# A change to a kernel

A Trainium2 kernel in Tile. Each change is traced through the code before it is run; then its result is given, and at the end why.

## The inputs

The reference program's inputs, by name, type and shape:

~~~text
x: float32 [8, 512, 256]
ctx_1024: float32 [8, 64, 256]
mask_BxSxS2_ik1: int32 [8, 512, 64]
L0_attn_W_q: float32 [256, 256]
L0_attn_W_k: float32 [256, 256]
L0_attn_W_v: float32 [256, 256]
L0_attn_W_o: float32 [256, 256]
L0_attn_W_down_kv: float32 [256, 64]
L0_attn_W_up_k: float32 [64, 256]
L0_attn_W_up_v: float32 [64, 256]
L0_ffn_W_exp: float32 [256, 1024]
L0_ffn_b_exp: float32 [1024]
L0_ffn_up_weights: float32 [10, 512, 2, 2]
L0_ffn_up_bias: float32 [1024]
L0_ffn_down_weights: float32 [10, 512, 2, 2]
L0_ffn_W_con: float32 [1024, 256]
L0_ffn_b_con: float32 [256]
L0_ffn_down_bias: float32 [256]
L1_attn_wq: float32 [1024, 256]
L1_attn_w_kv_down: float32 [128, 256]
L1_attn_w_k_up: float32 [1024, 128]
L1_attn_w_v_up: float32 [1024, 128]
L1_attn_wo: float32 [256, 1024]
L1_xattn_Wq1: float32 [256, 512]
L1_xattn_Wk1: float32 [256, 512]
L1_xattn_Wv1: float32 [256, 512]
L1_xattn_Wk2: float32 [256, 512]
L1_xattn_Wv2: float32 [256, 512]
L1_xattn_Wo: float32 [512, 256]
L1_xattn_bo: float32 [256]
L1_ffn_gamma: float32 [256]
L1_ffn_beta: float32 [256]
L1_ffn_router_w: float32 [8, 256]
L1_ffn_W1: float32 [8, 256, 1024]
L1_ffn_W2: float32 [8, 1024, 256]
~~~

## The kernel

This version passes the check below. Parts that the changes do not touch are left out, as marked.

~~~python
from contextlib import ExitStack, contextmanager
from functools import partial
import numpy as np
import concourse.bass as bass
import concourse.tile as tile
from concourse import mybir
from concourse._compat import with_exitstack
from concourse.masks import make_identity
F32 = mybir.dt.float32
I32 = mybir.dt.int32
AF = mybir.ActivationFunctionType
ALU = mybir.AluOpType
AX = mybir.AxisListType
PSUM = bass.MemoryType.PSUM
P = 128
S = 512
D = 256
S2 = 64
NT = S // P
KC = D // P
NEG = -1.0e30
LN_EPS = 1e-5
PE = mybir.EngineType.PE
SLOT = 2048
TILES = 2
def _pipeline(units, stages, later=None, pieces=1):
    units = list(units)
    stages = [s if isinstance(s, tuple) else (k, s) for k, s in enumerate(stages)]
    for step in range(len(units) + max(k for k, _ in stages)):
        for k, stage in stages:
            if 0 <= step - k < len(units):
                stage(*units[step - k])
        for _ in range(pieces):
            if later:
                later.pop(0)()
    while later:
        later.pop(0)()
@with_exitstack
def decoder_kernel(ctx: ExitStack, tc: tile.TileContext, a: dict, out: bass.AP):
    nc = tc.nc
    NB = a["x"].shape[0]
    NE = a["mo_w1"].shape[0]
    REGION = NB * S
    ETILES = REGION // P
    DOUBLES, SINGLES = 2 * REGION // (TILES * P), NE - 1
    EARLY = 2 * (REGION - S) // (TILES * P) - (NE - 1)
    ROW = D + NE + 1
    pe, act, dve, pool, sp = nc.tensor, nc.scalar, nc.vector, nc.gpsimd, nc.sync
    const = ctx.enter_context(tc.tile_pool(name="const", bufs=1))
    ring = ctx.enter_context(tc.tile_pool(name="ring", bufs=8))
    work = ctx.enter_context(tc.tile_pool(name="work", bufs=2))
    pp = {}
    @contextmanager
    def psum(name, s, t, o):
        pool_of = partial(tc.tile_pool, space=PSUM, reuse_waits="tile")
        with (
            pool_of(name=f"ps_s{name}", bufs=s) as pp["s"],
            pool_of(name=f"ps_t{name}", bufs=t) as pp["t"],
            pool_of(name=f"ps_o{name}", bufs=o) as pp["o"],
        ):
            pp["one"] = o == 1
            yield
    def phase(name):
        return tc.tile_pool(name=name, bufs=2, side="right", reuse_waits="tile")
    def slot(name):
        return ring.tile([P, SLOT], F32, tag="slot", name=name)
    def s_tile(name):
        return pp["s"].tile([P, 2, 512], F32, tag="s", name=name)
    def t_tile(name):
        return pp["t"].tile([P, 4, P], F32, tag="t", name=name)
    def o_tile(name):
        return pp["o"].tile([P, 512], F32, tag="o", name=name)
    def u_tile(name):
        return t_tile(name).rearrange("p i n -> p (i n)") if pp["one"] else o_tile(name)
    n_evac = [0]
    def evac(dst, src):
        n_evac[0] += 1
        if n_evac[0] % 2:
            dve.tensor_copy(dst, src)
        else:
            act.copy(dst, src)
    ident = const.tile([P, P], F32, name="ident")
    make_identity(nc, ident)
    mhalf = const.tile([P, NT], F32, name="mhalf")
    pool.memset(mhalf, -0.5)
    one = const.tile([1, 1], F32, name="one")
    pool.memset(one, 1.0)
    row16 = const.tile([P, 4], F32, name="row16")
# ... lines 89 to 92 left out
    aug = const.tile([P, 1], F32, name="aug")
    dve.tensor_reduce(aug, row16, AX.X, ALU.add)
    noaug = const.tile([P, 1], F32, name="noaug")
    dve.tensor_scalar(noaug, aug, -1.0, 1.0, ALU.mult, ALU.add)
    xs = [const.tile([P, NT, D], F32, name=f"x{b}") for b in range(NB)]
    def load_x(b):
        sp.dma_start(out=xs[b], in_=a["x"][b].rearrange("(i p) d -> p i d", p=P))
    load_x(0)
    def rows(w):
        return w.rearrange("(c p) n -> p c n", p=P)
# ... lines 103 to 106 left out
    wlat = w0[:, 1152:1280].rearrange("p (c n) -> p c n", c=KC)
    wupk = w0[0:64, 1280:1792]
    wupv = w0[0:64, 1792:2048]
    w1 = slot("w1")
    wq0 = w1[:, 0:1024].rearrange("p (c n) -> p c n", c=KC)
    fall, rise = w1[:, 1024:1536], w1[:, 1536:2048]
    wo0 = const.tile([P, KC, D], F32, name="wo0")
# ... lines 114 to 116 left out
    sp.dma_start(out=wdown, in_=rows(a["l0_wdown"]))
    sp.dma_start(out=wq0, in_=rows(a["l0_wq"]))
    sp.dma_start(out=wupk, in_=a["l0_wupk"])
    sp.dma_start(out=wupv, in_=a["l0_wupv"])
    sp.dma_start(out=fall, in_=a["decay"][0].partition_broadcast(P))
    sp.dma_start(out=rise, in_=a["decay"][S - 1].partition_broadcast(P))
    dve.tensor_scalar(rise, rise, float(np.exp(0.01 * (S - 1))), None, ALU.mult)
    for t in (fall, rise):
        dve.tensor_scalar(t, t, noaug, aug, ALU.mult, ALU.add)
    sp.dma_start(out=decay, in_=a["decay"].rearrange("(i p) n -> p i n", p=P))
    sp.dma_start(out=wo0, in_=rows(a["l0_wo"]))
    for b in range(1, NB):
        load_x(b)
    wup = slot("wup").rearrange("p (c n) -> p c n", c=KC)
# ... lines 131 to 133 left out
    upb = const.tile([P, 8], F32, name="upb")
    sp.dma_start(out=upb, in_=a["ff_upb"].rearrange("(c p) -> p c", p=P))
    dnb = const.tile([P, D], F32, name="dnb")
    dnb2 = work.tile([P, D], F32, tag="r", name="dnb2", bufs=1)
# ... lines 138 to 140 left out
    bo1 = const.tile([P, D], F32, name="bo1")
    sp.dma_start(out=bo1, in_=a["xa_bo"].partition_broadcast(P))
    ctxT = const.tile([P, KC, NB * S2], F32, name="ctxT")
    sp.dma_start(out=ctxT, in_=rows(a["ctxT"]))
    small = const.tile([P, 16], F32, name="small")
    sp.dma_start(out=small, in_=a["small"])
    hmask, rev = small[:, 0:8], small[:, 8:16]
    def transposed(dst, src, width=D):
        for c in range(width // P):
            t = t_tile("tT")
            for i in range(NT):
                pe.transpose(t[:, i, :], src[:, i, c * P : (c + 1) * P], ident)
            evac(dst[:, c, :], t.rearrange("p i n -> p (i n)"))
    def x_transposed(b):
        xT = work.tile([P, KC, S], F32, tag="xT", name="xT")
        transposed(xT, xs[b])
        return xT
    def normed(dst, r, on_act=False, then=None):
        st = work.tile([P, NT, 6], F32, tag="st", name="st")
        mv = work.tile([P, NT, 2], F32, tag="mv", name="mv")
        ve = work.tile([P, NT], F32, tag="ve", name="ve")
        rs = work.tile([P, NT], F32, tag="rs", name="rs")
# ... lines 163 to 167 left out
        def scaling(held=lambda instruction: instruction):
            if on_act:
                dve.scalar_tensor_tensor(ve, mv[:, :, 0], -1.0, rs, ALU.mult, ALU.mult)
            for i in range(NT):
                if on_act:
                    held(
                        act.activation(dst[:, i, :], r[:, i, :], AF.Identity, bias=ve[:, i : i + 1], scale=rs[:, i : i + 1])
                    )
                    continue
                dve.tensor_scalar(
                    dst[:, i, :], r[:, i, :], mv[:, i, 0:1], rs[:, i : i + 1], ALU.subtract, ALU.mult
                )
        if then is None:
            scaling()
        else:
            then.append(scaling)
    def r_tile():
        return work.tile([P, NT, D], F32, tag="r", name="r", bufs=1)
    def project_and_norm(b, lhs, w, n, plus, later=None):
        r = r_tile()
        def piece(i2):
            o = u_tile("o_out").rearrange("p (i n) -> p i n", i=2)
            for j in range(2):
                i = 2 * i2 + j
                for c in range(n):
                    pe.matmul(
                        o[:, j, :],
                        lhsT=lhs[:, c, i * P : (i + 1) * P],
                        rhs=w[:, c, :],
                        start=(c == 0),
                        stop=(c == n - 1),
                    )
            dve.tensor_tensor(r[:, 2 * i2 : 2 * i2 + 2, :], o, plus[:, 2 * i2 : 2 * i2 + 2, :], ALU.add)
            if i2 == NT // 2 - 1:
                normed(xs[b], r)
        for i2 in range(NT // 2):
            if later is None:
                piece(i2)
            else:
                later.append(partial(piece, i2))
    def p_tile(n=S, bufs=3):
        return ph.tile([P, 2, n], F32, tag="p", name="p", bufs=bufs)
    def pt_tile(bufs=2):
        return ph.tile([P, 2, NT, P], F32, tag="pt", name="pt", bufs=bufs)
    def col(name, n):
        return work.tile([P, n], F32, tag=name, name=name, bufs=4)
    def masked_softmax(s, p, m, n, scale, sums, at):
        nm = col("nm", 2)
        for j in range(2):
            dve.tensor_tensor_reduce(
# ... lines 218 to 226 left out
        for j in range(2):
            act.activation(
                p[:, j, 0:n], p[:, j, 0:n], AF.Exp,
                bias=nm[:, j : j + 1], scale=-1.0, accum_out=sums[:, at + j : at + j + 1],
            )
    def probs_transposed(p, pt, n):
        for j in range(2):
            t = t_tile("tP")
            for k in range(n):
                pe.transpose(t[:, k, :], p[:, j, k * P : (k + 1) * P], ident)
            evac(pt[j], t[:, 0:n, :])
    def butterfly_ops(bfly, bias_row, ahead=4):
        def in_turn(*operands):
            tc.keep_in_program_order(pool.tensor_tensor(*operands))
        def coef(name, k, at, rows_):
            w = bfly.tile([P, 512], F32, tag="coef", name="coef", bufs=ahead + 1)
            sp.dma_start(out=w[0:rows_], in_=a[name][k, at].partition_broadcast(rows_))
            return w
        def stage(name, k, ys, cross):
            stride = 2**k
            nb = 512 // stride
            to_a, to_b = cross
            for y, rows_, n in ys:
                v = y.rearrange("p c (k two s) -> p c k two s", two=2, s=stride)
                va, vb = [[v[:, c, :, j, :] for c in range(n)] for j in range(2)]
                def temp(name):
                    t = bfly.tile([P, KC, 512], F32, tag=name, name=name, bufs=1)
                    return [t[0:rows_, c].rearrange("p (k s) -> p k s", s=stride) for c in range(n)]
                def scaled_by(dst, src, w, rows_=rows_):
                    in_turn(dst, src, w[0:rows_].rearrange("p (k s) -> p k s", s=stride), ALU.mult)
                t1, t2 = temp("bt1"), temp("bt2")
                for at, dst, src in ((to_a, t1, vb), (to_b, t2, va), (0, va, va), (3, vb, vb)):
                    for c in range(n):
                        yield partial(coef, name, k, at, rows_) if c == 0 else None, partial(scaled_by, dst[c], src[c]), True
                    if at in (0, 3):
                        for c in range(n):
                            yield None, partial(in_turn, src[c], src[c], (t1 if at == 0 else t2)[c], ALU.add), False
        def stages():
            row = bias_row.unsqueeze(1)
            for k in range(10):
                yield from stage("ff_upw", k, ((wup, P, KC), (row, 1, 1)), (1, 2))
            for k in reversed(range(10)):
                yield from stage("ff_dnw", k, ((wdnT, P, KC),), (2, 1))
        waiting, coefs, last = [], 0, None
        for fetch, run, mult in stages():
            waiting.append((fetch and fetch(), run, mult))
            coefs += fetch is not None
            while coefs == ahead:
                w, run, mult = waiting.pop(0)
                if w is not None:
                    last, coefs = w, coefs - 1
                run(*([last] if mult else []))
                yield
        for w, run, mult in waiting:
            last = w if w is not None else last
            run(*([last] if mult else []))
            yield
    live = {}
    def qk_tiles():
        q = ph.tile([P, S], F32, tag="q", name="q")
        k = ph.tile([P, S], F32, tag="k", name="k")
        return q, k
    def l0_prepare(b):
        def turn(c):
            if c == 0:
                live["xT", b] = work.tile([P, KC, S], F32, tag="xT", name="xT")
            t = t_tile("tT")
            for i in range(NT):
                pe.transpose(t[:, i, :], xs[b][:, i, c * P : (c + 1) * P], ident)
            act.copy(live["xT", b][:, c, :], t.rearrange("p i n -> p (i n)"))
        def latent():
            xT = live["xT", b]
            latT = work.tile([P, S], F32, tag="lat", name="lat")
            o = t_tile("o_lat").rearrange("p i n -> p (i n)")
            for k in range(KC):
                pe.matmul(o[0:64, :], lhsT=wlat[:, k, :], rhs=xT[:, k, :], start=(k == 0), stop=(k == KC - 1))
            act.copy(latT[0:64, :], o[0:64, :])
            live["lat", b] = latT
        def values():
            latT = live["lat", b]
            v = vaug[b % 2]
            s = s_tile("s_v")
            for t in range(NT):
                pe.matmul(
                    s[:, t // 2, (t % 2) * D : (t % 2 + 1) * D],
                    lhsT=latT[0:64, t * P : (t + 1) * P],
                    rhs=wupv,
                    start=True,
                    stop=True,
                )
            act.copy(
                v[:, :, 0:272].rearrange("p i (h n) -> p i h n", n=17)[:, :, :, 0:16],
                s.rearrange("p j (i h n) -> p (j i) h n", i=2, n=16),
            )
        return [partial(turn, 0), partial(turn, 1), latent, values]
    def l0_project(b, g):
        xT, latT = live["xT", b], live["lat", b]
        q, k = qk_tiles()
        s = s_tile("s_qk")
        for c in range(KC):
            pe.matmul(s[:, 0, :], lhsT=wq0[:, c, g * P : (g + 1) * P], rhs=xT[:, c, :], start=(c == 0), stop=(c == KC - 1))
        pe.matmul(s[:, 1, :], lhsT=wupk[:, g * P : (g + 1) * P], rhs=latT[0:64, :], start=True, stop=True)
        act.copy(q, s[:, 0, :])
        act.activation(k, s[:, 1, :], AF.Identity, bias=aug)
        live["qk", b, g] = q, k
        live["mx", b, g] = col("mx", 16).rearrange("p (i j) -> p i j", i=NT)
        live["diag", b, g] = diags[g % 2]
    def l0_maxima(b, g, i):
        q, k = live["qk", b, g]
        mx = live["mx", b, g]
        unread = col("unread", 4)
        for pair in range(2):
            s = s_tile("s_sc")
            for j in range(2):
                h = 32 * (2 * pair + j)
                pe.matmul(
                    s[:, j, :], lhsT=q[h : h + 32, i * P : (i + 1) * P], rhs=k[h : h + 32, :], start=True, stop=True
                )
            for j in range(2):
                h = 2 * pair + j
                dve.tensor_tensor_reduce(
                    out=scored[:, h, :],
                    in0=s[:, j, :],
                    in1=decay[:, i, :],
                    scale=1.0,
                    scalar=-3.0e38,
                    op0=ALU.mult,
                    op1=ALU.max,
                    accum_out=mx[:, i, h : h + 1],
                )
        for h in range(4):
            dve.tensor_scalar(
                live["diag", b, g][:, i, h, :],
                scored[:, h, i * P : (i + 1) * P],
                mx[:, i, h : h + 1],
                None,
                ALU.subtract,
                ALU.add,
                accum_out=unread[:, h : h + 1],
            )
    def l0_shift(b, g):
        q, k = live.pop(("qk", b, g))
        mx = live.pop(("mx", b, g))
        dve.tensor_reduce(
            mneg.rearrange("p i (j r) -> p i j r", r=32)[:, :, :, 16], mx.unsqueeze(3), AX.X, ALU.max, negate=True
        )
        t = t_tile("tM")
        for i in range(NT):
            pe.transpose(t[:, i, :], mneg[:, i, :], ident)
        dve.tensor_tensor(q, q, t.rearrange("p i n -> p (i n)"), ALU.add)
        made = []
        for name, x, tab in (("kr", k, rise), ("kf", k, fall), ("qf", q, fall), ("qr", q, rise)):
            t = ph.tile([P, S], F32, tag=name, name=name)
            pool.tensor_tensor(t, x, tab, ALU.mult)
            made.append(t)
        live["st", b, g] = made
    def l0_probs(b, g, kt):
        kr, kf, qf, qr = live["st", b, g]
        diag = live["diag", b, g]
        keys = slice(kt * P, (kt + 1) * P)
        s2 = [s_tile("s_st") for _ in range(2)]
        heads = [(s2[h // 2][:, h % 2, :], h, slice(32 * h, 32 * h + 32)) for h in range(4)]
        if kt > 0:
            for s, h, r in heads:
                pe.matmul(s[:, 0 : kt * P], lhsT=kf[r, keys], rhs=qr[r, 0 : kt * P], start=True, stop=True)
        if kt < NT - 1:
            for s, h, r in heads:
                pe.matmul(s[:, (kt + 1) * P : S], lhsT=kr[r, keys], rhs=qf[r, (kt + 1) * P : S], start=True, stop=True)
        for s, h, r in heads:
            pe.transpose(s[:, keys], diag[:, kt, h, :], ident)
        pts = []
        for s in s2:
            pt = ph.tile([P, 2, S], F32, tag="pt", name="pt", bufs=3)
            tc.keep_in_program_order(act.activation(pt, s, AF.Exp, scale=1.0 / 16.0))
            pts.append(pt)
        live["pt", b, g, kt] = pts
    def l0_values(b, g, kt):
        pts = live.pop(("pt", b, g, kt))
        if kt == 0:
            live["o", b, g] = o_tile("o_pv")
        v, o = vaug[b % 2], live["o", b, g]
        for h in range(4):
            n = (4 * g + h) * 17
            pe.matmul(
                o[32 * h : 32 * h + 32, :],
                lhsT=v[:, kt, n : n + 32],
                rhs=pts[h // 2][:, h % 2, :],
                start=(kt == 0),
                stop=(kt == NT - 1),
            )
        if kt == NT - 1:
            oT = ph.tile([P, S], F32, tag="oT", name="oT", bufs=1)
            act.copy(oT, live.pop(("o", b, g)))
            live["oT", b, g] = oT
            del live["st", b, g], live["diag", b, g]
    def l0_finish(b, g):
        if g == 0:
            live["att", b] = work.tile([P, NT, D], F32, tag="att", name="att")
        oT, att = live.pop(("oT", b, g)), live["att", b]
        t = t_tile("tO")
        for i in range(NT):
            pe.transpose(t[:, i, :], oT[:, i * P : (i + 1) * P], ident)
        t = t.rearrange("p i (h n) -> p i h n", n=32)
        rsum = col("rsum", 16).rearrange("p (i h) -> p i h", i=NT)
        dve.reciprocal(rsum, t[:, :, :, 16])
        dve.tensor_tensor(
            att[:, :, g * 64 : (g + 1) * 64].rearrange("p i (h n) -> p i h n", h=4),
            t[:, :, :, 0:16],
            rsum.unsqueeze(3).to_broadcast([P, NT, 4, 16]),
            ALU.mult,
        )
    def l0_output(b):
        aT = ph.tile([P, KC, S], F32, tag="aT", name="aT", bufs=1)
        r = r_tile()
        def turn(c):
            t = t_tile("tT")
            for i in range(NT):
                pe.transpose(t[:, i, :], live["att", b][:, i, c * P : (c + 1) * P], ident)
            act.copy(aT[:, c, :], t.rearrange("p i n -> p (i n)"))
        def product(i2):
            o = t_tile("o_out").rearrange("p (j i) n -> p j (i n)", j=2)
            for j in range(2):
                i = 2 * i2 + j
                for c in range(KC):
                    pe.matmul(
                        o[:, j, :], lhsT=aT[:, c, i * P : (i + 1) * P], rhs=wo0[:, c, :], start=(c == 0), stop=(c == KC - 1)
                    )
            dve.tensor_tensor(r[:, 2 * i2 : 2 * i2 + 2, :], o, xs[b][:, 2 * i2 : 2 * i2 + 2, :], ALU.add)
            if i2 == 1:
                normed(xs[b], r, on_act=True, then=scalings)
        return [partial(turn, 0), partial(turn, 1), partial(product, 0), partial(product, 1)]
    with tc.tile_pool(name="bfly", bufs=1, side="right") as bfly, phase("l0_self") as ph, psum("a", 3, 1, 1):
        vaug = [ph.tile([P, NT, 288], F32, name=f"vaug{n}", bufs=1) for n in range(2)]
        mneg = ph.tile([P, NT, P], F32, name="mneg", bufs=1)
        pool.memset(mneg, 0.0)
        for n in range(2):
            pool.memset(vaug[n], 1.0)
        scored = slot("scored").rearrange("p (h n) -> p h n", h=4)
        diags = [slot(f"diag{i}").rearrange("p (i h n) -> p i h n", i=NT, h=4) for i in range(2)]
        bias_row = bfly.tile([1, 1024], F32, name="bias_row")
        sp.dma_start(out=bias_row, in_=a["ff_bexp"].rearrange("(o n) -> o n", o=1))
        butterfly = butterfly_ops(bfly, bias_row)
        units = [(b, g) for b in range(NB) for g in range(4)]
        later, scalings = [], []
        with tc.manual_schedule(engines={PE}):
            turn0, turn1, latent, values = l0_prepare(0)
            turn0()
            turn1()
            dve.tensor_tensor(wkT, wkT, wvT, ALU.add)
            o = o_tile("o_wlat")
            for c in range(KC):
                for k in range(KC):
                    pe.matmul(
                        o[:, c * 64 : (c + 1) * 64],
                        lhsT=wkT[:, k, c * P : (c + 1) * P],
                        rhs=wdown[:, k, :],
                        start=(k == 0),
                        stop=(k == KC - 1),
                    )
            act.copy(wlat.rearrange("p c n -> p (c n)"), o[:, 0 : KC * 64])
            latent()
            l0_project(*units[0])
            between = [values, partial(l0_project, *units[1])]
            for i in range(NT):
                l0_maxima(*units[0], i)
                if between:
                    between.pop(0)()
            l0_shift(*units[0])
            l0_project(*units[2])
            for i in range(2):
                l0_maxima(*units[1], i)
        for n, (b, g) in enumerate(units):
            maxima = [(*units[n + 2], i) for i in range(NT)] if n + 2 < len(units) else []
            if n == 0:
                maxima = [(*units[1], i) for i in range(2, NT)] + maxima
            if g == 0 and b + 1 < NB:
                later.extend(l0_prepare(b + 1))
            for kt in range(NT):
                l0_probs(b, g, kt)
                if kt:
                    l0_values(b, g, kt - 1)
                elif n:
                    l0_values(*units[n - 1], NT - 1)
                for _ in range(-(-len(maxima) // (NT - kt))):
                    l0_maxima(*maxima.pop(0))
                if kt == 1 and n + 1 < len(units):
                    l0_shift(*units[n + 1])
                if kt == 1:
                    if scalings:
                        scalings.pop(0)(tc.keep_in_program_order)
                elif kt == 2:
                    if n:
                        l0_finish(*units[n - 1])
                        if g == 0:
                            later.extend(l0_output(b - 1))
                else:
                    if kt and n + 3 < len(units):
                        l0_project(*units[n + 3])
                    if later:
                        later.pop(0)()
                for _ in range(3 - kt % 2):
                    next(butterfly, None)
        l0_values(*units[-1], NT - 1)
        l0_finish(*units[-1])
        later.extend(l0_output(NB - 1))
        for piece in later:
            piece()
        for scaling in scalings:
            scaling()
        for _ in butterfly:
            pass
        o = o_tile("o_bias")
        for f in range(8):
            pe.matmul(o[:, f : f + 1], lhsT=bias_row[0:1, f * P : (f + 1) * P], rhs=one, start=True, stop=True)
        dve.tensor_tensor(upb, o[:, 0:8], upb, ALU.add)
    banks = ExitStack()
    banks.enter_context(psum("b", 2, 2, 2))
    wqT = slot("wqT").rearrange("p (c n) -> p c n", c=KC)
    turned = slot("turned").rearrange("p (two j n) -> p two j n", two=2, j=2)
    kd_ku = slot("kd_ku")
    wkdT = kd_ku[:, 0:256].rearrange("p (c n) -> p c n", c=KC)
    wkuT = kd_ku[:, 256:1280]
    wvuT = slot("vu")[:, 0:1024]
    woT1 = slot("woT1").rearrange("p (c n) -> p c n", c=8)
    tabs = slot("tabs")
    cs = tabs[:, 0:1024].rearrange("p (t n) -> p t n", t=2)
    causal = tabs[:, 1024:1536]
    def weights_of_layer_1():
        sp.dma_start(out=wqT, in_=rows(a["at_wqT"]))
        sp.dma_start(out=wkdT, in_=rows(a["at_wkdT"]))
        sp.dma_start(out=wkuT, in_=a["at_wkuT"])
        sp.dma_start(out=wvuT, in_=a["at_wvuT"])
        sp.dma_start(out=cs[:, 0, :], in_=a["rope"][0])
        for h in range(0, P, 32):
            sp.dma_start(out=cs[h : h + 32, 1, :], in_=a["rope"][1][h ^ 32 : (h ^ 32) + 32, :])
        sp.dma_start(out=causal, in_=a["causal"])
        sp.dma_start(out=woT1, in_=rows(a["at_woT"]))
    def nothing(*_):
        pass
    def l0x_pre(b, i):
        if i:
            return
        xT = x_transposed(b)
        bd = ph.tile([P, KC, 8, S2], F32, tag="bd", name="bd")
        for c in range(KC):
# ... lines 572 to 577 left out
        mi = ph.tile([P, NT, S2], I32, tag="mi", name="mi")
        sp.dma_start(out=mi, in_=a["mask"][b].rearrange("(i p) k -> p i k", p=P))
        bias = ph.tile([P, NT, S2], F32, tag="bias", name="bias")
        dve.tensor_scalar(bias, mi, 1.0, 1.0e9, ALU.subtract, ALU.mult)
        live["xT", b], live["bd", b], live["bias", b] = xT, bd, bias
    def l0x_scores(b, i):
        xT, bd, bias = live["xT", b], live["bd", b], live["bias", b]
        s = s_tile("s_xs")
        for c in range(KC):
            pe.matmul(
                s[:, c, :],
                lhsT=xT[:, c, i * P : (i + 1) * P],
                rhs=bd[:, c].rearrange("p h k -> p (h k)"),
                start=True,
                stop=True,
            )
        p = p_tile().rearrange("p j n -> p (j n)")[:, 0:1024].rearrange("p (h k) -> p h k", h=16)
        mx, sums = col("mx16", 16), col("sums16", 16)
        dve.scalar_tensor_tensor(
            p,
            s.rearrange("p c (h k) -> p (c h) k", k=S2),
            0.25,
            bias[:, i, :].unsqueeze(1).to_broadcast([P, 16, S2]),
            ALU.mult,
            ALU.add,
        )
        dve.tensor_reduce(mx, p, AX.X, ALU.max)
        dve.tensor_tensor(p, p, mx.unsqueeze(2).to_broadcast([P, 16, S2]), ALU.subtract)
        act.activation(p, p, AF.Exp)
        dve.tensor_reduce(sums, p, AX.X, ALU.add)
        live["p", b, i] = p, sums
    def l0x_transposes(b, i):
        p, sums = live.pop(("p", b, i))
        pf = p.rearrange("p h k -> p (h k)")
        pt = pt_tile().rearrange("p j k n -> p (j k) n")
        for c in range(2):
            t = t_tile("tP")
            for h in range(4):
                pe.transpose(t[:, h, :], pf[:, (4 * c + h) * P : (4 * c + h + 1) * P], ident)
            evac(pt[:, 4 * c : 4 * c + 4, :], t)
        live["pt", b, i] = pt, sums
    def l0x_values(b, i):
        pt, sums = live.pop(("pt", b, i))
        o = o_tile("o_xpv")
        for h in range(8):
            pe.matmul(o[:, h * 32 : (h + 1) * 32], lhsT=pt[:, h, :], rhs=v2[:, b, h, :], start=True, stop=True)
        rsum = col("rsum16", 16)
        dve.reciprocal(rsum, sums)
        if i == 0:
            live["r", b] = ph.tile([P, NT, D], F32, tag="rx", name="rx", bufs=1)
# ... lines 628 to 635 left out
        if i == NT - 1:
            normed(xs[b], r)
            behind.extend(([nothing] if b == 0 else []) + [nothing] + ffn(b))
    behind = []
    def big_tile(name, bufs=1):
        return ph.tile([P, 8, S], F32, tag="big", name=name, bufs=bufs)
    def ffn(b):
        def start():
            live["xT", b] = x_transposed(b)
        def up(f2):
            xT = live["xT", b]
            s = s_tile("s_h")
            for j in range(2):
                f = 2 * f2 + j
                for c in range(KC):
                    pe.matmul(
                        s[:, j, :],
                        lhsT=wup[:, c, f * P : (f + 1) * P],
                        rhs=xT[:, c, :],
                        start=(c == 0),
                        stop=(c == KC - 1),
                    )
            g = ph.tile([P, 2, S], F32, tag="g", name="g", bufs=6)
            for j in range(2):
                f = 2 * f2 + j
                act.activation(g[:, j, :], s[:, j, :], AF.Gelu, bias=upb[:, f : f + 1])
            live["g", b, f2] = g
        def down(i2):
            if i2 == 0:
                xb = work.tile([P, NT, D], F32, tag="att", name="xb")
# ... lines 666 to 680 left out
            if i2 == NT // 2 - 1:
                normed(xs[b], r)
        return [start] + [partial(up, f2) for f2 in range(4)] + [partial(down, i2) for i2 in range(2)]
    with phase("l0_context_ffn") as ph:
        v2 = ph.tile([P, NB, 8, 32], F32, tag="v2", name="v2", bufs=1)
        pool.memset(v2, 0.0)
        for b in range(NB):
            for j in range(2):
                sp.dma_start(
# ... lines 690 to 693 left out
        wdn = ph.tile([P, 8, D], F32, tag="wdn", name="wdn", bufs=1)
        for f in range(0, 8, 2):
            t = t_tile("tW")
            for j in range(4):
                pe.transpose(t[:, j, :], wdnT[:, j % 2, (f + j // 2) * P : (f + j // 2 + 1) * P], ident)
            evac(wdn[:, f : f + 2, :].rearrange("p f n -> p (f n)"), t.rearrange("p j n -> p (j n)"))
        _pipeline(
            [(b, i) for b in range(NB) for i in range(NT)],
            [l0x_pre, l0x_scores, l0x_transposes, l0x_values],
            behind,
            pieces=2,
        )
    def big_tile(name, bufs=1):
        return ph.tile([P, 8, S], F32, tag="big", name=name, bufs=bufs)
    dram = ctx.enter_context(tc.tile_pool(name="dram", bufs=1, space=bass.MemoryType.DRAM))
    rows_in = dram.tile([NE * REGION, ROW], F32, name="rows_in")
    total = dram.tile([NB * S + P, D], F32, name="total")
    keep = ctx.enter_context(tc.tile_pool(name="routing", bufs=1))
    inumbers = keep.tile([P, NB * NT + NE], I32, name="inumbers")
    numbers = keep.tile([P, NB * NT + NE], F32, name="numbers")
    tokens_at = keep.tile([P, NB * NT + 1], F32, name="tokens_at")
    pool.iota(inumbers[:, 0 : NB * NT + 1], pattern=[[P, NB * NT + 1]], base=0, channel_multiplier=1)
    dve.tensor_copy(tokens_at, inumbers[:, 0 : NB * NT + 1])
    zero = keep.tile([P, ROW], F32, name="zero")
    pool.memset(zero, 0.0)
    dve.tensor_copy(zero[:, D + NE : D + NE + 1], tokens_at[:, NB * NT : NB * NT + 1])
    fills = rows_in.rearrange("(n r p) d -> n p r d", p=P, r=NT)
    for n in range(NE * REGION // (NT * P)):
# ... lines 722 to 724 left out
    def l1_prepare(b, c):
        cols = slice(c * P, (c + 1) * P)
        def turn():
            live["xT", b] = x_transposed(b)
        def latent():
            xT = live["xT", b]
            latT = work.tile([P, S], F32, tag="lat", name="lat")
            o = u_tile("o_lat")
            for k in range(KC):
                pe.matmul(o, lhsT=wkdT[:, k, :], rhs=xT[:, k, :], start=(k == 0), stop=(k == KC - 1))
            evac(latT, o)
            live["lat", b] = latT
        def q_and_k():
            xT, latT = live["xT", b], live["lat", b]
            s = s_tile("s_q")
            for kc in range(KC):
                pe.matmul(s[:, 0, :], lhsT=wqT[:, kc, cols], rhs=xT[:, kc, :], start=(kc == 0), stop=(kc == KC - 1))
            pe.matmul(s[:, 1, :], lhsT=wkuT[:, cols], rhs=latT, start=True, stop=True)
            qk = ph.tile([P, 2, S], F32, tag="qk", name="qk", bufs=3)
            other = turned[:, c % 2]
            dve.tensor_tensor(qk, s, cs[:, 0, :].unsqueeze(1).to_broadcast([P, 2, S]), ALU.mult)
            dve.tensor_tensor(other, s, cs[:, 1, :].unsqueeze(1).to_broadcast([P, 2, S]), ALU.mult)
            for h in range(0, P, 32):
                g = h ^ 32
                pool.dma_start(out=qk[h : h + 32], in_=other[g : g + 32], accum_op=ALU.add)
            live["qk", b, c] = qk
        def v():
            latT = live["lat", b]
            t = t_tile("t_v")
            for j in range(NT):
                pe.matmul(t[:, j, :], lhsT=latT[:, j * P : (j + 1) * P], rhs=wvuT[:, cols], start=True, stop=True)
            v = ph.tile([P, NT, P], F32, tag="vc", name="vc", bufs=3)
            act.copy(v, t)
            qk = live.pop(("qk", b, c))
            live["qkv", b, c] = qk[:, 0, :], qk[:, 1, :], v
        return ([turn, latent] if c == 0 else []) + [q_and_k, v]
    units = [(b, c) for b in range(NB) for c in range(8)]
    pieces_of = {u: l1_prepare(*u) for u in units}
    GROUPS = ((0, 1), (2,), (3,))
    def scaled(p, sums, n):
        rsum = col("rsum", 4)
        dve.reciprocal(rsum[:, 0:2], sums[:, 0:2])
        for j in range(2):
            dve.tensor_scalar(p[:, j, 0:n], p[:, j, 0:n], rsum[:, j : j + 1], None, ALU.mult)
    put_off = []
    def l1_scores(b, c, m):
        q, k, _ = live["qkv", b, c]
        s = s_tile("s_sc")
        width = sum(i + 1 for i in GROUPS[m]) * P
        p = ph.tile([P, 2, width], F32, tag=f"p{m}", name="p")
        sums = col("sums", 4)
        at = 0
        for i in GROUPS[m]:
            n = (i + 1) * P
            for j in range(2):
                h = 64 * j
                pe.matmul(
                    s[:, j, at : at + n],
                    lhsT=q[h : h + 64, i * P : (i + 1) * P],
                    rhs=k[h : h + 64, 0:n],
                    start=True,
                    stop=True,
                )
            at += n
        at = 0
        for g, i in enumerate(GROUPS[m]):
            n = (i + 1) * P
            masked_softmax(
# ... lines 793 to 797 left out
    def l1_blocks(m):
        ats = [sum(j + 1 for j in GROUPS[m] if j < i) for i in GROUPS[m]]
        return [
            [(i, at + k) for i, at in zip(GROUPS[m], ats) if k <= i] for k in range(GROUPS[m][-1] + 1)
        ]
    def l1_transposes(b, c, m):
        p = live.pop(("p", b, c, m))
        pt = pt_tile(bufs=3)
        order = [at for block in l1_blocks(m) for _, at in block]
        for j in range(2):
            t = t_tile("tP")
            for n, at in enumerate(order):
                pe.transpose(t[:, n, :], p[:, j, at * P : (at + 1) * P], ident)
            act.copy(pt[:, j, 0 : len(order), :], t[:, 0 : len(order), :])
        live["pt", b, c, m] = pt
    def out_done(b, c, o, w, n, plus, then=None):
        if c == 0:
            live["aT", b] = big_tile("aT")
        aT = live["aT", b]
        evac(aT[:, c, :], o)
        if c == n - 1:
            project_and_norm(b, aT, w, n, plus(), put_off)
            if then:
                then(b)
    def l1_values(b, c):
        _, _, v = live.pop(("qkv", b, c))
        o = o_tile("o_pv")
        for m in BEHIND:
            pt = live.pop(("pt", b, c, m))
            n = 0
            for k, block in enumerate(l1_blocks(m)):
                cols = slice(block[0][0] * P, (block[-1][0] + 1) * P)
                for j in range(2):
                    pe.matmul(
                        o[64 * j : 64 * (j + 1), cols],
                        lhsT=v[:, k, 64 * j : 64 * (j + 1)],
                        rhs=pt[:, j, n : n + len(block), :].rearrange("p k n -> p (k n)"),
                        start=(k == 0),
                        stop=(k == GROUPS[m][-1]),
                    )
                n += len(block)
        out_done(b, c, o, woT1, 8, lambda: xs[b])
    BEHIND = (1, 2, 0)
    with phase("l1_self") as ph, tc.manual_schedule(engines={PE}):
        for u, what in ((0, 0), (0, 0), (0, 0), (0, 0), (1, 0)):
            pieces_of[units[u]].pop(what)()
        for at in range(len(units) + 1):
            this = units[at] if at < len(units) else None
            before = units[at - 1] if at else None
            if this:
                b, c = this
                shared = pieces_of[b + 1, 0] if c == 5 and b + 1 < NB else []
                l1_scores(*this, 1)
                l1_scores(*this, 2)
                if shared:
                    shared.pop(0)()
                if at + 1 < len(units):
                    pieces_of[units[at + 1]].pop()()
# ... lines 856 to 882 left out
    HALF = (S + S2) // 2
# ... lines 884 to 896 left out
    def l1x_context_values(b):
        o = u_tile("o_v2")
        for kc in range(KC):
            pe.matmul(o, lhsT=ctxT[:, kc, b * S2 : (b + 2) * S2], rhs=wv2[:, kc, :], start=(kc == 0), stop=(kc == KC - 1))
        vx = [ph.tile([P, S], F32, tag=f"vx{n}", name="vx") for n in range(2)]
        evac(vx[0], o)
        for n in range(2):
            sp.dma_start(out=vx[1][S2 * n : S2 * (n + 1)], in_=vx[0][S2 * (1 - n) : S2 * (2 - n)])
        live["vx", b], live["vx", b + 1] = vx, vx[::-1]
    def l1x_share(b):
        live["xT", b] = x_transposed(b)
    def l1x_project(b, c, what):
        xT = live["xT", b]
        cols = slice(c * P, (c + 1) * P)
        if what == 0:
            q = ph.tile([P, S], F32, tag="q", name="q")
            live["qk", b, c] = q, ph.tile([P, S + 2 * S2], F32, tag="k", name="k")
# ... lines 914 to 935 left out
        v = ph.tile([P, NT, P], F32, tag="vc", name="vc", bufs=3)
        act.copy(v, t)
        live["qkv", b, c] = *live.pop(("qk", b, c)), v
    def l1x_ahead(b, c, i):
        nb, nc_ = (b, c + 1) if c < 3 else (b + 1, 0)
        if i != 1:
            if nb < NB:
                l1x_project(nb, nc_, {0: 0, 2: 1, 3: 2}[i])
        elif b + 1 < NB:
            if c == 1 and b % 2:
                l1x_context_values(b + 1)
            elif c == 2:
                l1x_share(b + 1)
    def l1x_scores(b, c, i):
        q, k, _ = live["qkv", b, c]
# ... lines 951 to 968 left out
    def l1x_transposes(b, c, i):
        p = live.pop(("p", b, c, i)).rearrange("p j n -> p (j n)")
        if i == 0:
            live["pt", b, c] = pts[c % 2], ph.tile([P, S], F32, tag="pt2", name="pt2")
# ... lines 973 to 981 left out
    def l1x_values(b, c, k):
# ... lines 983 to 986 left out
        _, _, v = live["qkv", b, c]
# ... lines 988 to 998 left out
        def plus():
            xb = work.tile([P, NT, D], F32, tag="att", name="xb")
            pool.tensor_tensor(xb, xs[b], bo1.unsqueeze(1).to_broadcast([P, NT, D]), ALU.add)
            return xb
        out_done(b, c, o, wo1, 4, plus, routed)
    gb = keep.tile([P, 2, KC], F32, name="gb")
    sp.dma_start(out=gb[:, 0, :], in_=a["mo_gamma"].rearrange("(c p) -> p c", p=P))
    sp.dma_start(out=gb[:, 1, :], in_=a["mo_beta"].rearrange("(c p) -> p c", p=P))
    rw = keep.tile([P, KC, NE], F32, name="rw")
    sp.dma_start(out=rw, in_=rows(a["mo_rwT"]))
    ones = keep.tile([P, P], F32, name="ones")
    under = keep.tile([P, P], F32, name="under")
# ... lines 1011 to 1014 left out
    steps = keep.tile([P, ETILES], F32, name="steps")
    region = keep.tile([P, NE], F32, name="region")
    count = keep.tile([P, NE], F32, name="count")
# ... lines 1018 to 1023 left out
    def e_tile(name):
        return work.tile([P, NT, NE], F32, tag=name, name=name, bufs=1)
    def e_col(name):
        return work.tile([P, NT], F32, tag=name, name=name, bufs=1)
    def over_e(c):
        return c.unsqueeze(2).to_broadcast([P, NT, NE])
    def over_i(c):
        return c.unsqueeze(1).to_broadcast([P, NT, NE])
    def route_norm(b):
        z = keep.tile([P, NT, ROW], F32, tag="zr", name="z")
        normed(z[:, :, 0:D], xs[b])
        dve.tensor_scalar(xs[b], xs[b], 2.0, None, ALU.mult)
        sp.dma_start(out=total[b * S : (b + 1) * S, :].rearrange("(i p) d -> p i d", p=P), in_=xs[b])
        live["z", b] = z
    def route_transposes(b):
        z = live["z", b]
        xnT = work.tile([P, KC, S], F32, tag="xT", name="xnT")
# ... lines 1041 to 1072 left out
    def greatest(pick, left):
        top, hit = e_col("top"), e_tile("hit")
        dve.tensor_reduce(top, left, AX.X, ALU.max)
        dve.tensor_tensor(hit, left, over_e(top), ALU.is_equal)
        dve.tensor_tensor(hit, hit, over_i(rev), ALU.mult)
        dve.tensor_reduce(top, hit, AX.X, ALU.max)
        dve.tensor_tensor(pick, over_i(rev), over_e(top), ALU.is_equal)
        return pick
    def route_picks(b):
# ... lines 1082 to 1086 left out
        picked = work.tile([P, NT + 1, NE], F32, tag="both", name="both", bufs=1)
        pool.memset(picked[:, NT, :], 0.0)
        both, z = picked[:, 0:NT, :], live["z", b]
# ... lines 1090 to 1093 left out
    def route_places(b):
        picks, picked = live.pop(("picks", b))
        o = u_tile("o_rank")
        tiles = picked.rearrange("p i e -> p (i e)")
# ... lines 1098 to 1106 left out
        for k in range(2):
            dve.tensor_tensor(hit, picks[k], rank, ALU.mult)
            dve.tensor_reduce(place, hit, AX.X, ALU.add)
            row = work.tile([P, NT], I32, tag=f"irow{k}", name="irow", bufs=2)
# ... lines 1111 to 1118 left out
    tables = ctx.enter_context(tc.tile_pool(name="tables", bufs=1))
    def e_vec(name):
        return tables.tile([P, NE], F32, name=name)
    def passed(dst, c, less, every, op):
        at = steps[:, 0 : ETILES : every]
        n = ETILES // every
        grid = tables.tile([P, NE, ETILES], F32, tag="grid", name="grid")[:, :, 0:n]
        dve.tensor_scalar(dst, c, -float(less), None, ALU.add)
        dve.tensor_tensor(grid, dst.unsqueeze(2).to_broadcast([P, NE, n]), at.unsqueeze(1).to_broadcast([P, NE, n]), op)
        dve.tensor_reduce(dst, grid, AX.X, ALU.add)
    def up_to(dst, n):
        t = tables.tile([P, NE, NE], F32, tag="cum", name="cum")
        dve.tensor_tensor(t, rev.unsqueeze(1).to_broadcast([P, NE, NE]), rev.unsqueeze(2).to_broadcast([P, NE, NE]), ALU.is_ge)
        dve.tensor_tensor(t, t, n.unsqueeze(1).to_broadcast([P, NE, NE]), ALU.mult)
        dve.tensor_reduce(dst, t, AX.X, ALU.add)
    def taken(dst, n, cum, limit):
        dve.tensor_tensor(dst, cum, n, ALU.subtract)
        dve.tensor_scalar(dst, dst, float(limit), None, ALU.min)
        dve.scalar_tensor_tensor(dst, cum, float(limit), dst, ALU.min, ALU.subtract)
    def look_up(e, tile_, mine, n, count_of, cum, first, size):
        spread = [P, n, NE]
        off = tables.tile([P, NE], F32, tag="off", name="off")
# ... lines 1141 to 1145 left out
        past = tables.tile([P, EARLY, NE], F32, tag="past", name="past")[:, 0:n]
# ... lines 1147 to 1155 left out
        none = tables.tile([P, EARLY], F32, tag="none", name="none")[:, 0:n]
        dve.tensor_scalar(none, e, NE - 0.5, float(NE * ETILES - TILES), ALU.is_gt, ALU.mult)
        dve.tensor_tensor(tile_, tile_, none, ALU.max)
    def whole_numbers(tab, name):
        dve.tensor_scalar(tab[:, 0, :], tab[:, 0, :], float(NE - 1), None, ALU.min)
        itab = tables.tile([1, 2, tab.shape[2]], I32, name=name)
        dve.tensor_copy(itab, tab[0:1])
        return itab
    tables_rows = ctx.enter_context(tc.tile_pool(name="rows", bufs=1))
    used = e_vec("used")
    mine1 = tables.tile([P, EARLY, NE], F32, name="mine1")
    LATE = DOUBLES - EARLY
    mine2 = tables.tile([P, LATE + SINGLES + 1, NE], F32, name="mine2")
    where = {}
    def early_blocks():
        full, cum = e_vec("full"), e_vec("cum1")
        passed(full, count, TILES * P, TILES, ALU.is_ge)
        up_to(cum, full)
        tab = tables.tile([P, 2, EARLY], F32, name="tab1")
        look_up(tab[:, 0, :], tab[:, 1, :], mine1, EARLY, full, cum, None, TILES)
        taken(used, full, cum, EARLY)
        itab = whole_numbers(tab, "itab1")
        for n in range(EARLY):
            where[n] = itab[:, :, n], mine1[:, n, :], TILES
    def late_blocks():
        tiles, pairs, cum, more = e_vec("tiles"), e_vec("pairs"), e_vec("cum2"), e_vec("more")
        n = LATE + SINGLES + 1
        tab = tables.tile([P, 2, n], F32, name="tab2")
# ... lines 1184 to 1205 left out
    def moe_load(n, into):
        at, _, size = where[n]
        cells = tables.tile([1, 2], I32, tag="cells", name="cells", bufs=8)
# ... lines 1209 to 1213 left out
        xr = into.tile([P, TILES, ROW], F32, tag="xr", name="xr")[:, 0:size]
# ... lines 1215 to 1218 left out
    def moe_pre(n):
        size = where[n][2]
        xr = live["load", n][0]
        xnT = ph.tile([P, KC, TILES * P], F32, tag="xnT", name="xnT")[:, :, 0 : size * P]
# ... lines 1223 to 1234 left out
    def moe_up(n):
        size = where[n][2]
        _, w1, _, _ = live["load", n]
        xnT = live.pop(("xnT", n))
        h = ph.tile([P, 8, TILES * P], F32, tag="h", name="h").rearrange("p f n -> p (f n)")[:, 0 : 8 * size * P]
# ... lines 1240 to 1255 left out
    def moe_down(n):
        _, mine, size = where[n]
        h = live.pop(("h", n))
        xr, _, w2, cells = live.pop(("load", n))
# ... lines 1260 to 1269 left out
        wt = ph.tile([P, TILES, NE], F32, tag="wt", name="wt", bufs=2)[:, 0:size]
        share = ph.tile([P, TILES], F32, tag="share", name="share", bufs=2)[:, 0:size]
        to = ph.tile([P, TILES], I32, tag="to", name="to", bufs=4)[:, 0:size]
# ... lines 1273 to 1277 left out
        y = ph.tile([P, TILES, D], F32, tag="y", name="y", bufs=3)
# ... lines 1279 to 1289 left out
    AHEAD = 1
    def routed(b):
        pieces = [partial(f, b) for f in (route_norm, route_transposes, route_odds, route_picks, route_places)]
        if b == NB - 1:
            last_route.extend(pieces[:1] + 2 * [nothing] + pieces[1:])
            return
        product = put_off.pop()
        put_off.extend([lambda: (product(), pieces[0]()), nothing] + pieces[1:])
        if b == NB - 2:
            put_off.append(early_blocks)
            put_off.extend(partial(moe_load, n, tables_rows) for n in range(AHEAD))
# ... lines 1301 to 1312 left out
    xrows = ctx.enter_context(tc.tile_pool(name="xrows", bufs=5, side="right"))
# ... lines 1314 to 1321 left out
    for b in range(NB):
        y = ph.tile([P, NT, D], F32, tag="y_out", name="y_out", bufs=4)
        normed(y, halves[b], on_act=True)
        act.dma_start(out=out[b].rearrange("(p i) d -> p i d", p=P), in_=y)
def _shape_constants():
# ... lines 1327 to 1334 left out
    rope = np.stack([np.tile(cos.T, (2, 1)), np.tile(sin.T, (2, 1))])
# ... lines 1336 to 1342 left out
def _padded_heads(w):
    w = w.reshape(w.shape[0], -1, 16)
    return np.pad(w, ((0, 0), (0, 0), (0, 16))).reshape(w.shape[0], -1)
# ... lines 1346 to 1348 left out
    def maps(w):
        return w.transpose(0, 2, 3, 1).reshape(10, 4, 512)
# ... lines 1351 to 1390 left out
def kernel(**inputs):
# ... lines 1392 to 1395 left out
    for name, v in _arrays(inputs).items():
        arrays[f"in_{name}"] = v
        args[name] = nc.dram_tensor(f"in_{name}", v.shape, mybir.dt.from_np(v.dtype), kind="ExternalInput").ap()
    out = nc.dram_tensor("out_0", arrays["in_x"].shape, F32, kind="ExternalOutput").ap()
# ... lines 1400 to 1404 left out
~~~

## The check

Each version is built for the chip and then run in the instruction-level simulator with its race detector on. The run must end, and the outputs must be finite and agree with the reference within bounds. A version can fail by a data race, a semaphore race, a deadlock, NaN or inf, wrong values, a read of memory that it has not written, or a refusal by the build. The simulator fills memory that was never written with NaN and refuses most reads of bytes that still belong to an earlier tile. Tile gives a tile its slot at its first write; tiles of one tag take their slots in the order in which the code first writes them, while other ready work may be reordered; a deadlock over slots is found when the kernel is built.

## Change 1, to the kernel above

~~~diff
--- before.py
+++ after.py
@@ -331,6 +331,19 @@
         live["qk", b, g] = q, k
         live["mx", b, g] = col("mx", 16).rearrange("p (i j) -> p i j", i=NT)
         live["diag", b, g] = diags[g % 2]
+    def l0_queries(b, g):
+        live["qk", b, g] = q, k = qk_tiles()
+        o = t_tile("t_q").rearrange("p i n -> p (i n)")
+        for c in range(KC):
+            pe.matmul(o, lhsT=wq0[:, c, g * P : (g + 1) * P], rhs=live["xT", b][:, c, :], start=(c == 0), stop=(c == KC - 1))
+        act.copy(q, o)
+    def l0_keys(b, g):
+        q, k = live["qk", b, g]
+        o = t_tile("t_k").rearrange("p i n -> p (i n)")
+        pe.matmul(o, lhsT=wupk[:, g * P : (g + 1) * P], rhs=live["lat", b][0:64, :], start=True, stop=True)
+        act.activation(k, o, AF.Identity, bias=aug)
+        live["mx", b, g] = col("mx", 16).rearrange("p (i j) -> p i j", i=NT)
+        live["diag", b, g] = diags[g % 2]
     def l0_maxima(b, g, i):
         q, k = live["qk", b, g]
         mx = live["mx", b, g]
@@ -467,7 +480,7 @@
         sp.dma_start(out=bias_row, in_=a["ff_bexp"].rearrange("(o n) -> o n", o=1))
         butterfly = butterfly_ops(bfly, bias_row)
         units = [(b, g) for b in range(NB) for g in range(4)]
-        later, scalings = [], []
+        scalings = []
         with tc.manual_schedule(engines={PE}):
             turn0, turn1, latent, values = l0_prepare(0)
             turn0()
@@ -495,42 +508,59 @@
             l0_project(*units[2])
             for i in range(2):
                 l0_maxima(*units[1], i)
-        for n, (b, g) in enumerate(units):
-            maxima = [(*units[n + 2], i) for i in range(NT)] if n + 2 < len(units) else []
-            if n == 0:
-                maxima = [(*units[1], i) for i in range(2, NT)] + maxima
-            if g == 0 and b + 1 < NB:
-                later.extend(l0_prepare(b + 1))
-            for kt in range(NT):
-                l0_probs(b, g, kt)
-                if kt:
-                    l0_values(b, g, kt - 1)
-                elif n:
-                    l0_values(*units[n - 1], NT - 1)
-                for _ in range(-(-len(maxima) // (NT - kt))):
-                    l0_maxima(*maxima.pop(0))
-                if kt == 1 and n + 1 < len(units):
-                    l0_shift(*units[n + 1])
-                if kt == 1:
-                    if scalings:
+        def shared(n, kt):
+            b, g = units[n]
+            between, behind = [], []
+            ahead, done = prepared.get(b + 1), outputs.get(b - 1)
+            if n + 3 < len(units) and kt < 2:
+                behind.append(partial((l0_queries, l0_keys)[kt], *units[n + 3]))
+            if kt == 1 and n + 1 < len(units):
+                between.append(partial(l0_shift, *units[n + 1]))
+            if kt == 2 and n:
+                between.append(partial(l0_finish, *units[n - 1]))
+            if ahead:
+                if (g, kt) in ((0, 0), (0, 3)):
+                    between.append(ahead[kt // 3])
+                if (g, kt) in ((0, 3), (1, 3)):
+                    behind.append(ahead[2 + g])
+            if done:
+                if g == 1 and kt in (0, 3):
+                    between.append(done[kt // 3])
+                if g == 2 and kt in (2, 3):
+                    behind.append(done[kt])
+            return between, behind
+        prepared, outputs = {}, {}
+        with tc.manual_schedule(engines={PE}):
+            for n, (b, g) in enumerate(units):
+                maxima = [(*units[n + 2], i) for i in range(NT)] if n + 2 < len(units) else []
+                if n == 0:
+                    maxima = [(*units[1], i) for i in range(2, NT)] + maxima
+                if g == 0 and b + 1 < NB:
+                    prepared[b + 1] = l0_prepare(b + 1)
+                if g == 1 and b:
+                    outputs[b - 1] = l0_output(b - 1)
+                for kt in range(NT):
+                    between, behind = shared(n, kt)
+                    values = [partial(l0_values, b, g, kt - 1)] if kt else [partial(l0_values, *units[n - 1], NT - 1)] if n else []
+                    l0_probs(b, g, kt)
+                    if between or not behind:
+                        behind = values + behind
+                    else:
+                        between = values
+                    for piece in between:
+                        piece()
+                    for _ in range(-(-len(maxima) // (NT - kt))):
+                        l0_maxima(*maxima.pop(0))
+                    for piece in behind:
+                        piece()
+                    if kt == 1 and scalings:
                         scalings.pop(0)(tc.keep_in_program_order)
-                elif kt == 2:
-                    if n:
-                        l0_finish(*units[n - 1])
-                        if g == 0:
-                            later.extend(l0_output(b - 1))
-                else:
-                    if kt and n + 3 < len(units):
-                        l0_project(*units[n + 3])
-                    if later:
-                        later.pop(0)()
-                for _ in range(3 - kt % 2):
-                    next(butterfly, None)
-        l0_values(*units[-1], NT - 1)
-        l0_finish(*units[-1])
-        later.extend(l0_output(NB - 1))
-        for piece in later:
-            piece()
+                    for _ in range(3 - kt % 2):
+                        next(butterfly, None)
+            l0_values(*units[-1], NT - 1)
+            l0_finish(*units[-1])
+            for piece in l0_output(NB - 1):
+                piece()
         for scaling in scalings:
             scaling()
         for _ in butterfly:
~~~

### Trace

1. Diff by hunk.
   - Hunk 1 adds `l0_queries` (a `t_tile`, matmul, `act.copy` into a new `q`) and `l0_keys` (a `t_tile`, matmul, activation into `k`, then `mx` and `diag`).
   - Hunk 2 drops the list `later`.
   - Hunk 3 adds `shared`, which spreads pieces over (g, kt) as `between` and `behind`. It adds the dicts `prepared` and `outputs`, puts the unit loop under `manual_schedule(engines={PE})`, and replaces `l0_project(*units[n + 3])` at kt=3 by queries at kt=0 and keys at kt=1.
   - Tags touched include PSUM `s`, `t`, `o` with 3, 1 and 1 buffers, and SBUF `q`, `k`, `mx`, `xT`, `lat`, `att`, `aT`, `r`.

2. PSUM size and operands. `psum("a", 3, 1, 1)` is unchanged: 3 × 2 banks + 1 + 1 = 8 banks. `t_q` and `t_k` are [128, 512] fp32, 2 KiB, one bank, so each matmul keeps to one bank as the Trainium skill's PSUM page requires. The queries group uses `start=(c == 0)` and `stop` on the second product. `act.copy(q, o)` is a ScalarE read of PSUM, which is legal. `wupk` is `w0[0:64, ...]` and meets `lat[0:64, :]`, so the partitions agree. No new operand is illegal.

3. Are names present before they are read?
   - For b=0, `live["xT", 0]` and `live["lat", 0]` come from the prologue `turn0`, `turn1`, `latent`. Unit 0 asks for units[3] = (0,3), so both exist.
   - For the next batch, queries of (b+1,0) run at (b,1), kt=0. Both turns ran at (b,0), kt=0 and kt=3, so `xT` is complete.
   - `latent` is `ahead[2]` at (b,0), kt=3, and the keys of (b+1,0) run at (b,1), kt=1, so `lat` is present.
   - `values` is `ahead[3]` at (b,1), kt=3. It writes `vaug[(b+1) % 2]`, whose last reader, `l0_values` of (b-1,3) at kt 3, ran at (b,0), kt=0.
   - `l0_finish` of unit n-1 runs at kt=2, after `l0_values(*units[n - 1], NT - 1)` at kt=0 made `oT`.
   - `l0_output(b-1)` starts at (b,1), after the finish of (b-1,3) at (b,0), kt=2. Its `normed` appends to `scalings` at (b,2), kt=3, popped at (b,3), kt=1. For the last batch the loop after the block empties the list.
   Name order holds throughout.

4. The single `o` slot. `o_pv` of unit n is first written at its kt=1 and copied out at unit n+1's kt=0, ahead of the next `o_pv` at that unit's kt=1. Queries and keys take `t`, not `o`, so `o` does not clash.

5. How many `q` slots exist? `qk_tiles` calls `ph.tile([P, S], F32, tag="q", name="q")` with no `bufs`, and `phase` opens its pool with `bufs=2`. So two slots serve tag `q`, and nothing else printed in this phase uses that tag.

6. Which `q` tiles are live as the loop starts? The prologue projects units 0 and 1, filling both slots. It then runs `l0_shift(*units[0])`, whose last pool multiplies end the use of q0, and projects unit 2 into q0's slot. At entry, q1 and q2 hold the two slots. q1 is still to be read by the maxima (1, i=2..3) and by `l0_shift(*units[1])`; q2 by the maxima of unit 2 and by `l0_shift(*units[2])` at n=1.

7. n=0, kt=0 by hand. `shared(0, 0)`: n + 3 = 3 < 4·NB for any NB ≥ 1, so `behind` gets `l0_queries(*units[3])`. No shift is listed, since that needs kt == 1. With NB > 1, `turn0` is in `between`. `values` is empty as n is 0. `maxima` has 2 + 4 = 6 entries, so -(-6 // 4) = 2 run: (1,2) and (1,3). Their reads of q1 need only `s` slots. Then `l0_queries` runs: two matmuls write `t_q` into the only `t` slot, and `act.copy(q, o)` makes the first write of q3.

8. What must happen before that copy? q3 needs a `q` slot. q2 is live until n=1. q1 is released only after all its accessors, among them the following in `l0_shift(*units[1])`: `dve.tensor_tensor(q, q, t.rearrange(...), ALU.add)` and the pool multiplies for `qf` and `qr`. That shift sits at n=0, kt=1, from `if kt == 1 and n + 1 < len(units): between.append(partial(l0_shift, *units[n + 1]))`.

9. Can the shift go ahead while the copy waits? It begins with `t = t_tile("tM")` and `pe.transpose(t[:, i, :], mneg[:, i, :], ident)`. Tag `t` has one slot, held by `t_q`. `t_q` is released only after its reader, `act.copy(q, o)`. Tiles of one tag are first written in code order, and PE is fixed in program order here, so `tM` cannot come before `t_q`. The circle is:
   - the copy into q3 waits for q1's release;
   - q1's release waits for the shift's add and multiplies;
   - the add waits for the `tM` transposes;
   - the transposes wait for the `t` slot;
   - the `t` slot waits for the copy into q3.
   No engine's timing breaks it.

10. Is there an escape through the replaced code's timing? Before the change, `l0_project(*units[n + 3])` ran at kt=3, two steps after `l0_shift(*units[n + 1])` at kt=1, so q1 was done with; its `s` tile also came from a tag the shift does not need. The new `l0_keys` at kt=1 is in `behind`, after the shift in `between`, so `k` by itself would be fine. Only the queries at kt=0 precede the shift.

11. Remaining places. `xT` of b+1 takes the slot of b-1, last read by queries of (b-1,3) at (b-1,0), kt=0, so it is free. `aT` and `r`, with one buffer each, are reused a full batch apart. `normed` is partly left out; no unseen line of it bears on the circle, which lies in fully printed functions.

12. Weighing. Slot counts of two for `q` and one for `t` close a cycle in the first trip of the loop, on every schedule. No race or value fault is met earlier, as the slot cycle is found while the kernel is built. The forecast is a deadlock over slots at build time.

Verdict before the run: it deadlocks (chance of passing: 3 in 100).

### Result

The version deadlocked.

~~~text
DeadlockException: Deadlock detected!
Tile both_20248 (needed by I-20249, InstMemset from kernel.py::1118) is waiting for a slot of tag 'both' (without tag= or offset=, a tile's tag is its name) of pool 'work' (bufs=1); all of that tag's slots are held by both_19419.
Tile coef_513 (needed by I-514, InstDMACopy from kernel.py::243) is waiting for a slot of tag 'coef' (without tag= or offset=, a tile's tag is its name) of pool 'bfly' (bufs=5); all of that tag's slots are held by coef_387, coef_389, coef_391, coef_396, coef_472.
Tile kr_635 (needed by I-636, InstTensorTensor from kernel.py::393) is waiting for a slot of tag 'kr' (without tag= or offset=, a tile's tag is its name) of pool 'l0_self' (bufs=2); all of that tag's slots are held by kr_276, kr_425.
Tile kf_637 (needed by I-638, InstTensorTensor from kernel.py::393) is waiting for a slot of tag 'kf' (without tag= or offset=, a tile's tag is its name) of pool 'l0_self' (bufs=2); all of that tag's slots are held by kf_278, kf_427.
Tile wqT_6984 (needed by I-7011, InstDMACopy from kernel.py::585) is waiting for a slot of tag 'slot' of pool 'ring' (bufs=8); all of that tag's slots are held by decay_94, diag0_154, diag1_155, scored_153, w0_91, w1_92, wdnT_116, wup_115.
Tile q_377 (needed by I-382, InstTensorCopy from kernel.py::339) is waiting for a slot of tag 'q' (without tag= or offset=, a tile's tag is its name) of pool 'l0_self' (bufs=2); all of that tag's slots are held by q_230, q_284.
Tile tM_419 (needed by I-420, InstMatmult from kernel.py::388) is waiting for a slot of tag 't' of pool 'ps_ta' (bufs=1); all of that tag's slots are held by t_q_379.
If the tiles on a line above must be live at the same time, raise bufs= for their tag or give some of them another tag.
  line 1430, in kernel: with tile.TileContext(nc) as tc:
~~~

## Trying a fix

Step 9 found this circle. q_377 is q3 of `l0_queries` and finds both slots held by q_230 and q_284; tM_419 is unit 1's shift behind t_q_379. Queries must follow that shift, so they move to kt=1 and keys to kt=2.

~~~diff
--- before.py
+++ after.py
@@ -513,6 +513,6 @@
             between, behind = [], []
             ahead, done = prepared.get(b + 1), outputs.get(b - 1)
-            if n + 3 < len(units) and kt < 2:
-                behind.append(partial((l0_queries, l0_keys)[kt], *units[n + 3]))
+            if n + 3 < len(units) and kt in (1, 2):
+                behind.append(partial((l0_queries, l0_keys)[kt - 1], *units[n + 3]))
             if kt == 1 and n + 1 < len(units):
                 between.append(partial(l0_shift, *units[n + 1]))
~~~

At kt=1 the shift in `between` ends the use of q and k of unit n+1 before the queries in `behind` take `t`. Keys at kt=2 still precede the maxima of unit n+3 at the next unit, and `lat` is ready. Each step has at most one `t` user ahead of `l0_values`, so `pt` should drain. The remaining risk is a hidden second circle under the fixed PE order. No tile is added, so space stays as it was. Chance of passing: 85 in 100.

The patched version passed the check.

The run confirms that the build no longer meets the circle, and the check found no second fault; the patched version was not run on a chip. The patch cures the fault. It gives up the early place: queries and keys each come one step later, still before the old kt=3. "Queries must follow that shift" holds only while tag `q` has two slots; a third would also open the circle, if space allows.

## Why change 1 failed

The rule is the code's slot counts, two for tag `q` and one for `t`, plus Tile's order of first writes within one tag: a tile whose slot is freed only by later work must not hold up that work. Before the change, `l0_project(*units[n + 3])` ran at kt=3, after the shift, and drew its PSUM tile from tag `s`. The message's `kr`, `kf`, `coef`, `wqT` and `both` lines are likely consequences.

On a chip. The build stops while the instructions are being ordered, so no program exists and nothing reaches a chip.

The trace in hindsight. The forecast was right, and by the true cause. Steps 7 to 9 decided it.

Step 9 has one slip: "It begins with `t = t_tile("tM")`". `l0_shift` begins with two `live.pop` calls and the `dve.tensor_reduce` into `mneg`; the tile comes after. The circle stands.

Recounted and right: 8 banks, six maxima giving two calls at kt=0, units[3] below 4·NB. Step 11 met left-out lines in `normed`, off the circle. Its "reused a full batch apart" fails at the end: `l0_output(NB - 2)` runs in units (NB-1, 1) and (NB-1, 2), and `l0_output(NB - 1)` follows right after the loop. That too is off the circle, and the patched version keeps those places and passed. The trace named no second fault, and none showed.

To carry over. When a piece that fills a single-slot PSUM tile and copies it into a new tile of a full tag is moved earlier in the code, check that whatever releases that tag's oldest tile does not itself come later and need the same PSUM slot.
